# A change to a kernel

A Trainium2 kernel in raw Bass. Each change is traced through the code before it is run; then its result is given, and at the end why.

## The inputs

From the reference program:

~~~python
kernel_name = 'mk_adj_resnorm_d2_adj_r2_12ec9a'
~~~

The reference program's inputs, by name, type and shape:

~~~text
x: float32 [4096, 128]
adj: float32 [4096, 4096]
L0_gnn_gcn_w: float32 [128, 128]
L0_gnn_gcn_b: float32 [128]
L0_gnn_ln_g: float32 [128]
L0_gnn_ln_b: float32 [128]
L0_gnn_w_in: float32 [128, 512]
L0_gnn_conv_w: float32 [256, 4]
L0_gnn_conv_b: float32 [256]
L0_gnn_w_xp: float32 [256, 40]
L0_gnn_w_dt: float32 [8, 256]
L0_gnn_b_dt: float32 [256]
L0_gnn_A_log: float32 [256, 16]
L0_gnn_D_skip: float32 [256]
L0_gnn_w_out: float32 [256, 128]
L1_gnn_x2: float32 [4096, 128]
L1_gnn_eps1: float32 [1]
L1_gnn_eps2: float32 [1]
L1_gnn_W1: float32 [3, 128, 128]
L1_gnn_b1: float32 [3, 128]
L1_gnn_W2: float32 [3, 128, 128]
L1_gnn_b2: float32 [3, 128]
L1_gnn_Wm: float32 [128, 256]
L1_gnn_bm: float32 [128]
~~~

## The kernel

This version passes the check below. Parts that the changes do not touch are left out, as marked.

~~~python
import concourse.bass as bass
from concourse import mybir
from contextlib import ExitStack
F32 = mybir.dt.float32
ALU = mybir.AluOpType
ACT = mybir.ActivationFunctionType
P = 128
N = 4096
D = 128
T = 512
NC = N // T
JT = T // P
G = 2
Q = 32
S = 16
R = 8
KC = 4
HALO = KC - 1
L = 3
NBLK = N // T
RING = 4
SLOTS = 4
SLOTS_C = 3
AHEAD = 2
KEEP = 5
EPS = 1e-5
PIECES = 2
STAGES = 4
MOVES_0 = 2
WARM, WARM_W = 2, 256
LOG_EXP = "natural_log_exp_and_others"
ROW_B = 16
ROW_DT = (0, 64)
XP = 64
XP_ROWS = 16 + 2 * S
PACK = {}
_at = 0
for _n, _w in (("gcn_w", D), ("w_in", 4 * P), ("w_xp", G * (R + 2 * S)), ("w_out", G * D),
               ("W1", L * D), ("W2", L * D), ("Wm", 2 * D),
               ("ln_g", 1), ("ln_b", 1), ("conv_w", G * KC), ("conv_b", G),
               ("D_skip", G), ("A_log", G * S), ("b1", L), ("b2", L)):
    PACK[_n] = (_at, _at + _w)
    _at += _w
PACK_W = _at
def row(what, n, columns):
    return [(what, n, m) for m in columns]
ALL = range(NBLK)
ONE, X, X2, X1, DOUBLE = ("x", "x2"), ("x",), ("x2",), ("x1",), ("x2", "x1")
def mixed(*lists):
    return [b for q in range(max(len(p) for p in lists)) for p in lists for b in p[q:q + 1]]
RAMP = row(X, 0, ALL)
FILL_BLOCKS = row(X, 1, ALL)
FILL = {"gcn": 12, "in_x": 7, "x_proj": 3, "dt": 10}
CHUNK_BLOCKS = [
    [(("x2", "x"), 2, 0)] + row(ONE, 2, ALL[1:]) + row(ONE, 3, ALL[:2]),
    row(ONE, 3, ALL[2:]) + row(ONE, 4, ALL[:4]),
    row(ONE, 4, ALL[4:]) + row(X, 5, ALL[:6]) + row(X1, 2, (0, 1)) + row(X, 5, (6, 7)) + row(X1, 3, (0, 1))
    + row(X, 6, (0,)),
    row(X, 6, (1,)) + row(X1, 4, (0, 1)) + mixed(row(X, 6, ALL[2:]), row(X2, 0, ALL[3:])) + row(DOUBLE, 0, ALL[:3]),
    row(X, 7, (0,)) + row(DOUBLE, 1, (0, 1)) + mixed(row(X, 7, ALL[1:]), row(X2, 1, ALL[4:])) + row(DOUBLE, 1, (2, 3)),
    row(DOUBLE, 5, ALL[:4]) + row(X2, 5, (5, 6)) + row(DOUBLE, 5, (4,)) + row(X2, 5, (7,))
    + row(X1, 2, (2, 3, 4)) + row(X1, 4, (2, 3, 4)) + row(X1, 3, (2, 3, 4)),
    row(DOUBLE, 6, (0,)) + row(X1, 7, (0, 1)) + row(DOUBLE, 6, ALL[1:5]) + row(X2, 6, (6, 7)) + row(DOUBLE, 6, (5,))
    + row(X1, 0, (3, 4, 5)) + row(X1, 1, (4, 5)),
    row(X2, 7, (0, 1)) + row(DOUBLE, 7, ALL[2:6]) + row(X2, 7, (7,)) + row(DOUBLE, 7, (6,))
    + row(X1, 2, (5, 6)) + row(X1, 3, (5, 6)) + row(X1, 4, (5, 6)),
]
AFTER_BLOCKS = row(X1, 0, (6,)) + row(X1, 1, (6,)) + row(X1, 6, (6,)) + row(X1, 5, (5, 6))
TAIL_BLOCKS = [b for n in range(NC) for b in row(X1, n, (NC - 1,))]
X2_ROWS = (2, 3, 4, 0, 1, 5, 6, 7)
X1_FIRST = (0, 1, 5, 6)
SUMS = [("two", 2, (0, 1)), ("two", 3, (0, 1)),
        ("two", 4, (0, 1)), ("two", 0, (0, 1, 2)),
# ... lines 74 to 79 left out
BANK = [bank for bank, _, _ in SUMS]
LOADS = RAMP + FILL_BLOCKS
FIRST = []
for _blocks in CHUNK_BLOCKS:
    FIRST.append(len(LOADS))
    LOADS = LOADS + _blocks
AFTER_AT = len(LOADS)
LOADS = LOADS + AFTER_BLOCKS
TAIL_AT = len(LOADS)
LOADS = LOADS + TAIL_BLOCKS
assert sorted((part, n, m) for what, n, m in LOADS for part in what) == sorted(
    (part, n, m) for part in ("x", "x1", "x2") for n in range(NC) for m in range(NBLK))
def chunk_blocks(c):
    return CHUNK_BLOCKS[c]
def block_steps(blk):
    return [(part, jt) for part in blk[0] for jt in range(JT)]
def blocks_with(part, n):
    return [i for i, blk in enumerate(LOADS) if part in blk[0] and blk[1] == n]
FIRST_OF = {(part, n): blocks_with(part, n)[0] for part in ("x", "x2") for n in range(NC)}
LAST_OF = {(part, n): blocks_with(part, n)[-1] for part in ("x", "x2") for n in range(NC)}
X2_DOUBLE = [n for n in X2_ROWS if LOADS[LAST_OF["x2", n]][0] == DOUBLE]
SUM_OF = {i: next(q for q, (_, n, ms) in enumerate(SUMS) if blk[1] == n and blk[2] in ms)
          for i, blk in enumerate(LOADS) if "x1" in blk[0]}
OPENS = [min(i for i in SUM_OF if SUM_OF[i] == q) for q in range(len(SUMS))]
CLOSES = [max(i for i in SUM_OF if SUM_OF[i] == q) for q in range(len(SUMS))]
assert CLOSES == sorted(CLOSES)
def sum_before(no):
    return max([q for q in range(no) if BANK[q] == BANK[no]], default=-1)
def origin(c):
    return 4
def mlps(c):
    if c == 0:
        return []
    if c < NC - 1:
        return [(c - 1, (25, 27, 29, 31))]
    return [(6, (6, 9, 12, 15)), (7, (22, 24, 26, 28))]
def chain_steps(c):
    table = {}
    def put(unit, half, name, n):
        table.setdefault((unit, half), []).append((name, n))
    put(0, 1, "z", c)
    if c:
        put(1, 1, "out", c - 1)
    for q, halves in mlps(c):
        for l, at in enumerate(halves):
            put(at // 2, at % 2, f"mlp{l}", q)
    if c + 1 < NC:
        at = tuple(2 * origin(c) + q for q in (-2, 4, 9, 12))
        for name, q in zip(("gcn", "in_x", "x_proj", "dt"), at):
            put(q // 2, q % 2, name, c + 1)
    return table
COST = {"z": 2, "out": 2, "in_x": 2}
def spread_blocks(c):
    table = chain_steps(c)
    blocks = range(FIRST[c], FIRST[c] + len(chunk_blocks(c)))
    parts = []
    for i in blocks:
        what, _, m = LOADS[i]
        if what == ONE and m == NBLK - 2:
            parts += [(b, q) for lo in (0, JT) for b in (i, i + 1) for q in range(lo, lo + JT)]
        elif what != ONE or m < NBLK - 2:
            parts += [(i, q) for q in range(len(block_steps(LOADS[i])))]
    assert sorted(parts) == [(i, q) for i in blocks for q in range(len(block_steps(LOADS[i])))]
    fixed = [sum(COST.get(name, 1) for name, _ in table.get((u, h), ())) for u in range(S) for h in range(2)]
    share = (len(parts) + sum(fixed)) / (2 * S)
    done, at, units = 0.0, 0, []
    for slot in range(2 * S):
        done += fixed[slot]
        segment = []
        while at < len(parts) and (done + 0.5 <= share * (slot + 1) or slot == 2 * S - 1):
            i, q = parts[at]
            if segment and segment[-1][0] == i:
                segment[-1] = (i, segment[-1][1], q + 1)
            else:
                segment.append((i, q, q + 1))
            done += 1
            at += 1
        units.append(segment)
    return [[units[2 * u], units[2 * u + 1]] for u in range(S)]
BLOCKS = [spread_blocks(c) for c in range(NC)]
def unit_of(i, q):
    return next(((c, u) for c in range(NC) for u in range(S) for h in range(2)
                 for b, lo, hi in BLOCKS[c][u][h] if b == i and lo <= q < hi), None)
UNIT_OF = {i: unit_of(i, len(block_steps(LOADS[i])) - 1) for i in range(FIRST[0], FIRST[-1] + len(chunk_blocks(NC - 1)))}
def rows_complete(n, part):
    i = LAST_OF[part, n]
    return unit_of(i, block_steps(LOADS[i]).index((part, JT - 1)))
def sums_added(c, unit):
    return sum(1 for i in CLOSES if i in UNIT_OF and UNIT_OF[i] < (c, unit))
def sums_here(c, unit):
    before = (c, unit - 1) if unit else (c - 1, S - 1)
    return [no for no, i in enumerate(CLOSES) if UNIT_OF.get(i) == before]
for _no, _i in enumerate(OPENS):
    if BANK[_no] == "two" and _i in UNIT_OF:
        _c, _u = unit_of(_i, block_steps(LOADS[_i]).index(("x1", 0)))
        assert UNIT_OF[CLOSES[_no]][0] == _c and (_c, _u) >= (_c, 1)
        assert _c == NC - 1 or UNIT_OF[CLOSES[_no]][1] < origin(_c) + 2 or _u > origin(_c) + 5
def two_layer_graph_kernel(nc, blocks, x_d, x2_d, pack_d, w_dt_d, eps1_d, eps2_d, bm_d, gb_d, rows_d, out_d):
    ctx = ExitStack()
    with ctx:
        def sb(name, shape, dt=F32):
            return ctx.enter_context(nc.sbuf_tensor(name, shape, dt))
        def pb(name, shape=(P, T)):
            return ctx.enter_context(nc.psum_tensor(name, list(shape), F32))
        def sem(name):
            return ctx.enter_context(nc.semaphore(name))
        x_s = sb("x_s", [P, N // P, D])
        x2_s = sb("x2_s", [P, N // P, D])
        ring = sb("ring", [P, RING, JT, T])
# ... lines 189 to 191 left out
        dtu = sb("dtu", [P, 2, G, T])
        gate = sb("gate", [P, G, T])
        y = sb("y", [P, 2, G, T])
        bh = sb("bh", [P, 3, G, T])
        prod = sb("prod", [P, 2, G, T])
        spread = sb("spread", [P, SLOTS, T])
# ... lines 198 to 205 left out
        dbc = sb("dbc", [P, T])
        mb = sb("mb", [P, 2, T])
        x1 = sb("x1", [P, KEEP, JT, D])
# ... lines 209 to 215 left out
        A = sb("A", [P, G, S])
# ... lines 217 to 228 left out
        def w(name):
            return pack[:, PACK[name][0]:PACK[name][1]]
# ... lines 231 to 239 left out
        hr4 = hr[:, :].rearrange("p (t n) -> p t n", t=JT)
        r4 = dbc[:, :].rearrange("p (t n) -> p t n", t=JT)
        p_x = pb("p_x")
        p_x2 = pb("p_x2")
        p_two = pb("p_two")
        p_dA = [pb("p_dA0"), pb("p_dA1")]
        p_h = pb("p_h", (P, G, T))
        p_m = pb("p_m")
        p_m4 = p_m[:, :].rearrange("p (t n) -> p t n", t=JT)
        gb_tiles = gb[:, :].rearrange("p (t n) -> p t n", t=1).to_broadcast([P, JT, D])
        bm_tiles = bm[:, :].rearrange("p (t n) -> p t n", t=1).to_broadcast([P, JT, D])
        def both(row):
            return row.rearrange("p (g t) -> p g t", g=1).to_broadcast([P, G, T])
        s_pack, s_wdt, s_consts_in = sem("s_pack"), sem("s_wdt"), sem("s_consts_in")
        s_xs = [sem(f"s_xs{i}") for i in range(NBLK)]
        s_x2s = [sem(f"s_x2s{i}") for i in range(NBLK)]
        s_zero, s_A, s_idle = sem("s_zero"), sem("s_A"), sem("s_idle")
        s_wx3, s_scales, s_one_row = (sem(n) for n in ("s_wx3", "s_scales", "s_one_row"))
        s_bxzp, s_win, s_bias = (sem(n) for n in ("s_bxzp", "s_win", "s_bias"))
        s_tile = [sem(f"s_tile{i}") for i in range(PIECES * JT)]
        s_blk = [sem(f"s_blk{i}") for i in range(RING)]
        s_blk_used = sem("s_blk_used")
        s_rows, s_dA = sem("s_rows"), sem("s_dA")
        s_spread = [sem(f"s_spread{i}") for i in range(SLOTS)]
        s_spread_C = [sem(f"s_spread_C{i}") for i in range(SLOTS_C)]
        s_bmul, s_scan, s_cmul = sem("s_bmul"), sem("s_scan"), sem("s_cmul")
        s_state, s_acc = sem("s_state"), sem("s_acc")
        s_px, s_px2, s_ax, s_ax2 = (sem(n) for n in ("s_px", "s_px2", "s_ax", "s_ax2"))
        s_h0, s_gcn, s_gb, s_relu, s_hst, s_hrs, s_norm, s_turn, s_h = (sem(n) for n in (
            "s_h0", "s_gcn", "s_gb", "s_relu", "s_hst", "s_hrs", "s_norm", "s_turn", "s_h"))
        s_xc, s_halo, s_xcopy, s_xcv, s_tap, s_conv, s_u = (sem(n) for n in (
            "s_xc", "s_halo", "s_xcopy", "s_xcv", "s_tap", "s_conv", "s_u"))
        s_z, s_zcopy, s_gate = sem("s_z"), sem("s_zcopy"), sem("s_gate")
        s_dbcp, s_xpart, s_xsum, s_dbc = (sem(n) for n in ("s_dbcp", "s_xpart", "s_xsum", "s_dbc"))
        s_dtp, s_abs, s_sp, s_dtsum, s_dt, s_dtu, s_yinit = (sem(n) for n in (
            "s_dtp", "s_abs", "s_sp", "s_dtsum", "s_dt", "s_dtu", "s_yinit"))
        s_ysum, s_yg, s_o, s_r, s_stats, s_rv, s_shift, s_x1 = (sem(n) for n in (
            "s_ysum", "s_yg", "s_o", "s_r", "s_stats", "s_rv", "s_shift", "s_x1"))
        s_mm2, s_mr2, s_res0, s_res1, s_two_add = (sem(n) for n in ("s_mm2", "s_mr2", "s_res0", "s_res1", "s_two_add"))
        s_l, s_f, s_mg, s_fr, s_fst, s_fv, s_fin, s_fin_dve = (sem(n) for n in (
            "s_l", "s_f", "s_mg", "s_fr", "s_fst", "s_fv", "s_fin", "s_fin_dve"))
        s_out = [sem(f"s_out{i}") for i in range(STAGES)]
        def wait(eng, s, value):
            if value > 0:
                eng.wait_ge(s, value)
        def filled(i):
            return s_blk[i % RING], 16 * (i // RING + (i % RING >= PIECES))
        def sum_bank(no):
            return {"two": p_two, "x": p_x, "x2": p_x2}[BANK[no]]
        def stage(k):
            return dtu[:, k % STAGES // 2, k % 2, :].rearrange("p (t n) -> p t n", t=JT)
        def last_r(k):
            return prod[:, k % 4 // 2, k % 2, :].rearrange("p (t n) -> p t n", t=JT)
        def fcount(k, l):
            done = 0
            for t in range(NC + 5):
                for ll in (2, 1, 0):
                    kk = t - 1 - ll
                    if 0 <= kk < NC:
                        done += 1
                        if (kk, ll) == (k, l):
                            return done
            return 0
        def normalise(eng, k, tiles, part, s_done):
            if k >= STAGES:
                eng.wait_ge(s_out[k % STAGES], 16 * (k // STAGES))
            eng.wait_ge(s_fv, 2 * part + 2)
            for q in tiles:
                last = eng.tensor_scalar(stage(k)[:, q, :], last_r(k)[:, q, :], mv[:, k % 4, q, 0:1],
                                         rstd[:, k % 4, q:q + 1], ALU.subtract, ALU.mult)
            last.then_inc(s_done, 1)
        def end_parts(k):
            if not 0 <= k < NC:
                return []
            if k < NC - 1:
                return [(k, slice(0, JT))]
            return [(k, slice(0, JT // 2)), (k + 1, slice(JT // 2, JT))]
        def sums_of_y(i):
            return (S - 1) * (i // S) + min(i % S + 1, S - 1) if i >= 0 else 0
        def layer_bank(l):
            return (p_dA[0][:, :], p_dA[1][:, :], p_h[:, 0, :])[l]
        def merge_bank(part):
            return (p_h[:, 1, :], p_m[:, :])[part % 2].rearrange("p (t n) -> p t n", t=JT)
        block = ctx.enter_context(nc.Block())
        @block.sync
        def _(sp_):
            def load(i):
                _, n, m = LOADS[i]
                wait(sp_, s_blk_used, i - RING + 1)
                sp_.dma_start(ring[:, i % RING, :, :], blocks[n, m]).then_inc(s_blk[i % RING], 16)
            for i in range(PIECES):
                for jt in range(JT):
                    sp_.dma_start(ring[:, i, jt, :], blocks[0, i, :, jt]).then_inc(s_tile[JT * i + jt], 16)
            for k in range(PIECES, NBLK):
                load(k)
            for row in ROW_DT:
                sp_.dma_start(w_dt[row:row + R + 1, :], w_dt_d).then_inc(s_wdt, 16)
            sp_.dma_start(scale1[:, :], eps1_d).then_inc(s_consts_in, 16)
            sp_.dma_start(scale2[:, :], eps2_d).then_inc(s_consts_in, 16)
# ... lines 339 to 359 left out
        def _(pe):
            def first(i, part, jt):
                _, n, m = LOADS[i]
                bank, tiles, s_taken, taken = ((p_x, x_s, s_ax, n) if part == "x" else
                                               (p_x2, x2_s, s_ax2, X2_ROWS.index(n)))
                opens = jt == 0 and i == FIRST_OF[part, n]
                closes = jt == JT - 1 and i == LAST_OF[part, n]
                if opens:
                    wait(pe, s_taken, taken)
                if part == "x2" and jt == 0 and i < FIRST[1]:
                    pe.wait_ge(s_x2s[m], 16)
                return pe.matmul(bank[:, :], tiles[:, JT * m + jt, :], ring[:, i % RING, jt, :],
                                 start=opens, stop=closes)
            def second(i, jt, chunk, unit):
# ... lines 374 to 379 left out
                if opens:
# ... lines 381 to 385 left out
                    else:
                        pe.wait_ge(s_zcopy, G * (chunk + 1))
                        if unit > origin(chunk) and chunk + 1 < NC:
                            pe.wait_ge(s_dtu, G * (chunk + 1) + 1)
                return pe.matmul(sum_bank(no)[:, :], x1[:, m % KEEP, jt, :], ring[:, i % RING, jt, :],
                                 start=opens, stop=closes)
            def block_part(i, lo, hi, chunk=NC - 1, unit=S):
                steps = block_steps(LOADS[i])
                if lo == 0 and i >= PIECES:
                    pe.wait_ge(*filled(i))
                for q in range(lo, hi):
                    part, jt = steps[q]
                    last = second(i, jt, chunk, unit) if part == "x1" else first(i, part, jt)
                    if q == len(steps) - 1:
                        last.then_inc(s_blk_used, 1)
                    elif part in ("x", "x2") and jt == JT - 1 and i == LAST_OF[part, LOADS[i][1]]:
                        last.then_inc(s_px if part == "x" else s_px2, 1)
            def adjacency(c, unit, half):
                for i, lo, hi in BLOCKS[c][unit][half]:
                    block_part(i, lo, hi, c, unit)
            def step(name, n):
                if name == "gcn":
# ... lines 408 to 412 left out
                    for t in range(JT):
                        last = pe.matmul(p_m4[:, t, :], ax[:, n % 2, P * t:P * (t + 1)], gcn_w, start=True, stop=True)
                    last.then_inc(s_gcn, 1)
                elif name == "in_x":
                    pe.wait_ge(s_h, n + 1)
                    if n == 0:
                        pe.wait_ge(s_h0, 1)
                        pe.wait_ge(s_win, 1)
                    pe.matmul(p_m[:, :], w_in[:, 0:P], hr[:, :], start=True, stop=True).then_inc(s_xc, 1)
                    wait(pe, s_zcopy, G * n)
                    if n >= 1:
                        pe.wait_ge(s_two_add, 1 + sums_added(n - 1, origin(n - 1) + 2))
                    pe.matmul(p_two[:, :], w_in[:, P:2 * P], hr[:, :], start=True, stop=True).then_inc(s_xc, 1)
                elif name == "z":
                    pe.wait_ge(s_dtu, G * (n + 1))
                    wait(pe, s_res0, n - 1)
                    pe.matmul(p_m[:, :], w_in[:, P * G:P * (G + 1)], hr[:, :], start=True, stop=True).then_inc(s_z, 1)
                    pe.wait_ge(s_two_add, 1 + sums_added(n, 0))
                    pe.matmul(p_two[:, :], w_in[:, P * (G + 1):P * (G + 2)], hr[:, :],
                              start=True, stop=True).then_inc(s_z, 1)
                elif name == "x_proj":
                    pe.wait_ge(s_u, G * (n + 1))
# ... lines 435 to 437 left out
                elif name == "dt":
                    pe.wait_ge(s_dbc, n + 1)
                    for g, bank in ((1, p_two), (0, p_m)):
                        rows = slice(ROW_DT[g], ROW_DT[g] + R + 1)
                        pe.matmul(bank[:, :], w_dt[rows, P * g:P * (g + 1)], dbc[rows, :],
                                  start=True, stop=True).then_inc(s_dtp, 1)
                elif name == "out":
                    pe.wait_ge(s_yg, n + 1)
# ... lines 446 to 454 left out
                elif name == "mlp0":
                    pe.wait_ge(s_ax2, n + 1)
                    if n < 6:
                        pe.wait_ge(s_dtu, G * (n + 3))
                    elif n == 6:
                        pe.wait_ge(s_r, NC - 1)
                    else:
                        pe.wait_ge(s_res0, n)
                    pe.matmul(p_m[:, :], W2[:, 0, :], ax2[:, n % 2, :], start=True, stop=True).then_inc(s_mm2, 1)
                elif name in ("mlp1", "mlp2"):
                    l = int(name[3])
                    pe.wait_ge(s_mr2, L * n + l)
                    pe.matmul(p_m[:, :], W2[:, l, :], mb[:, (l - 1) % 2, :], start=True, stop=True).then_inc(s_mm2, 1)
                elif name == "mlp3":
                    pe.wait_ge(s_mr2, L * n + L)
                    for t in range(JT):
                        last = pe.matmul(p_m4[:, t, :], mb[:, 0, P * t:P * (t + 1)], Wm[:, 1, :],
                                         start=True, stop=True)
                    last.then_inc(s_mm2, 1)
            pe.wait_ge(s_idle, 1)
            for _ in range(WARM):
                pe.matmul(p_m[:, 0:WARM_W], sq[:, 0:P], sq[:, 0:WARM_W], start=True, stop=True)
            for k in range(NBLK):
                if k:
                    pe.wait_ge(s_xs[k], 16)
                if k < PIECES:
                    for jt in range(JT):
                        pe.wait_ge(s_tile[JT * k + jt], 32 if k == 0 and jt < 2 else 16)
                        block_part(k, jt, jt + 1)
                else:
                    block_part(k, 0, JT)
            pe.wait_ge(s_pack, 16)
            for q in range(2 * G):
                last = pe.matmul(p_h[:, 1, q:q + 1], w_in[:, P * q:P * (q + 1)], w("ln_b"), start=True, stop=True)
            last.then_inc(s_bxzp, 1)
            pe.wait_ge(s_wx3, 1)
            pe.wait_ge(s_wdt, 32)
            tile = 0
            for name in ("gcn", "in_x", "x_proj", "dt"):
                step(name, 0)
                for _ in range(FILL.get(name, 0)):
                    block_part(NBLK + tile // JT, tile % JT, tile % JT + 1)
                    tile += 1
            assert tile == JT * len(FILL_BLOCKS)
            for c in range(NC):
                table = chain_steps(c)
                for unit in range(S):
                    for half in range(2):
                        for name, n in table.get((unit, half), ()):
                            step(name, n)
                        adjacency(c, unit, half)
            block_part(AFTER_AT, 0, JT)
            step("out", NC - 1)
            for i in range(AFTER_AT + 1, TAIL_AT):
                block_part(i, 0, JT)
            for t in range(NC + 5):
                if t < NC:
                    block_part(TAIL_AT + t, 0, JT)
                if 0 <= t - 4 < NC:
                    k = t - 4
                    pe.wait_ge(s_f, fcount(k, 2))
                    for part, tiles in end_parts(k):
                        wait(pe, s_fr, part - 1)
                        for jt in range(JT)[tiles]:
                            last = pe.matmul(merge_bank(part)[:, jt, :], sq[:, P * jt:P * (jt + 1)], Wm[:, 0, :],
                                             start=True, stop=True)
                        last.then_inc(s_mg, 1)
                for l, src in ((2, ax[:, 1, :]), (1, hr[:, :]), (0, None)):
                    k = t - 1 - l
                    if 0 <= k < NC:
# ... lines 525 to 527 left out
                        else:
                            pe.wait_ge(s_two_add, SUM_OF[TAIL_AT + k] + 2)
                            wait(pe, s_f, fcount(k - 1, 0))
                            moving = acc2[:, T * k:T * (k + 1)]
                        pe.matmul(layer_bank(l), W1[:, l, :], moving, start=True, stop=True).then_inc(s_l, 1)
        @block.scalar
        def _(act):
            def decay(c, unit):
                i = S * c + unit
                if unit == 0:
                    act.wait_ge(s_dt, G * (c + 1))
                for g in range(G):
                    wait(act, s_scan, G * (i - 1) + g + 1)
                    act.activation(p_dA[g][:, :], dt_[:, c % 2, g, :], ACT.Exp,
                                   scale=A[:, g, unit:unit + 1]).then_inc(s_dA, 1)
            def spread_row(i):
                c, unit = i // S, i % S
                if unit == 0:
                    act.wait_ge(s_rows, 16 * (c + 1))
                wait(act, s_bmul, i - SLOTS + 1)
                act.dma_start(spread[:, i % SLOTS, :],
                              rows_d[c % 2, unit:unit + 1, :].to_broadcast([P, T])).then_inc(s_spread[i % SLOTS], 16)
            def spread_row_C(i):
                c, unit = i // S, i % S
                if unit == 0:
                    act.wait_ge(s_rows, 16 * (c + 1))
                wait(act, s_cmul, i - SLOTS_C + 1)
                act.dma_start(spread_C[:, i % SLOTS_C, :], rows_d[c % 2, S + unit:S + unit + 1, :].to_broadcast([P, T])
                              ).then_inc(s_spread_C[i % SLOTS_C], 16)
            def take_x(n):
                if LOADS[LAST_OF["x", n]][0] == ONE:
                    act.wait_ge(s_px, n - 1)
                else:
                    act.wait_ge(s_blk_used, LAST_OF["x", n] + 1)
                wait(act, s_gcn, n - 1)
                act.activation(ax[:, n % 2, :], p_x[:, :], ACT.Copy).then_inc(s_ax, 1)
            def take_x2(n):
                q = X2_ROWS.index(n)
                if LOADS[LAST_OF["x2", n]][0][-1] == "x2":
                    act.wait_ge(s_blk_used, LAST_OF["x2", n] + 1)
                else:
                    act.wait_ge(s_px2, 1 + X2_DOUBLE.index(n))
                wait(act, s_mm2, 4 * (q - 2) + 1)
                act.activation(ax2[:, q % 2, :], p_x2[:, :], ACT.Copy).then_inc(s_ax2, 1)
            def step(name, n):
                b = n % 2
                if name == "norm":
                    act.wait_ge(s_hst, 2 * n + 2)
                    act.activation(rstd[:, 2 + b, :], mv[:, 2 + b, :, 1], ACT.Ln, bias=eps_t[:, :]).then_inc(s_hrs, 1)
                    act.wait_ge(s_hrs, 4 * n + 1)
                    act.activation(rstd[:, 2 + b, :], rstd[:, 2 + b, :], ACT.Exp, scale=-0.5).then_inc(s_hrs, 1)
                    act.wait_ge(s_hrs, 4 * n + 2)
                    act.activation(nrstd_h[:, :], rstd[:, 2 + b, :], ACT.Copy, scale=-1.0).then_inc(s_hrs, 1)
                    act.wait_ge(s_hrs, 4 * n + 3)
                    for t in range(JT):
                        last = act.activation(shift_h[:, t:t + 1], mv[:, 2 + b, t, 0:1], ACT.Copy,
                                              scale=nrstd_h[:, t:t + 1])
                    last.then_inc(s_hrs, 1)
                    act.wait_ge(s_hrs, 4 * n + 4)
                    for t in range(JT):
                        last = act.activation(sq4[:, t, :], sq4[:, t, :], ACT.Identity,
                                              bias=shift_h[:, t:t + 1], scale=rstd[:, 2 + b, t:t + 1])
                    last.then_inc(s_norm, 1)
                elif name == "moves":
                    act.wait_ge(s_turn, n + 1)
                    wait(act, s_z, G * n)
                    for q in range(P // Q if n else MOVES_0):
                        for r in range(P // Q):
                            last = act.activation(hr4[Q * r:Q * (r + 1), :, Q * q:Q * (q + 1)],
                                                  turned[Q * q:Q * (q + 1), :, Q * r:Q * (r + 1)], ACT.Copy)
                    last.then_inc(s_h, 1)
                elif name == "in_x":
                    if n == 0:
# ... lines 601 to 619 left out
                elif name == "silu":
                    wait(act, s_dtu, G * n)
                    wait(act, s_yinit, G * n)
                    for g, bank in ((0, p_m), (1, p_two)):
# ... lines 624 to 630 left out
                elif name == "x_part":
                    act.wait_ge(s_dbcp, n + 1)
                    act.activation(sq[0:XP_ROWS, :], p_m[XP:XP + XP_ROWS, :], ACT.Copy).then_inc(s_xpart, 1)
                elif name == "rows":
                    act.wait_ge(s_xsum, n + 1)
                    act.dma_start(rows_d[b], dbc[ROW_B:ROW_B + 2 * S, :]).then_inc(s_rows, 16)
                    act.activation(dbc[ROW_DT[1]:ROW_DT[1] + R + 1, :], dbc[0:R + 1, :], ACT.Copy).then_inc(s_dbc, 1)
                elif name == "softplus":
                    for q, (g, bank) in enumerate(((1, p_two), (0, p_m))):
# ... lines 640 to 679 left out
            def steps_of(c):
                table = {}
                def put(unit, name, n):
                    table.setdefault(unit, []).append((name, n))
                put(0, "z", c)
                if c:
                    put(2, "x1", c - 1)
                if c == NC - 1:
                    put(2, "silu_gate", c)
                    put(2, "log_exp", c)
                for q, halves in mlps(c):
                    for l, at in enumerate(halves[:L]):
                        put(at // 2, f"mlp{l}", q)
                if c + 1 < NC:
                    o = origin(c)
                    put(o - 1, "norm", c + 1)
                    put(o, "moves", c + 1)
                    put(o + 2, "in_x", c + 1)
                    put(o + 3, "silu", c + 1)
                    put(o + 3, "silu_gate", c)
                    put(o + 3, "log_exp", c)
                    put(o + 4, "x_part", c + 1)
                    put(o + 5, "rows", c + 1)
                    put(o + 6, "softplus", c + 1)
                    put(o + 7, "dt_copy", c + 1)
                    put(o + 7, "y_init", c + 1)
                return table
# ... lines 707 to 713 left out
                elif k > 4:
                    act.wait_ge(*filled(k - 3))
                act.dma_start(x_s[:, JT * k:JT * (k + 1), :], x_d[k]).then_inc(s_xs[k], 16)
            act.dma_start(pack[:, :], pack_d).then_inc(s_pack, 16)
            act.preload_act_table_set(LOG_EXP)
            act.wait_ge(s_pack, 16)
            act.activation(A[:, :, :], w("A_log").rearrange("p (g s) -> p g s", g=G), ACT.Exp).then_inc(s_A, 1)
            act.wait_ge(s_A, 1)
            act.activation(A[:, :, :], A[:, :, :], ACT.Copy, scale=-1.0).then_inc(s_A, 1)
            take_x(0)
            for name in ("norm", "moves", "in_x", "silu", "log_exp", "x_part", "rows", "softplus", "dt_copy", "y_init"):
                step(name, 0)
                if name == "norm":
                    act.wait_ge(s_scales, 1)
                if name == "softplus":
                    for i in range(AHEAD):
                        spread_row(i)
            act.wait_ge(s_A, 2)
            for i in range(SLOTS_C):
                spread_row_C(i)
                if AHEAD + i < SLOTS:
                    spread_row(AHEAD + i)
            decay(0, 0)
            for c in range(NC):
                table = steps_of(c)
                for unit in range(S):
                    i = S * c + unit
                    if unit < S - 1:
                        decay(c, unit + 1)
                    elif c + 1 < NC:
                        decay(c + 1, 0)
                    if i + SLOTS < S * NC:
                        spread_row(i + SLOTS)
                    if i and i - 1 + SLOTS_C < S * NC:
                        spread_row_C(i - 1 + SLOTS_C)
                    if c == 0 and unit == 0:
                        take_x(1)
                    for name, n in table.get(unit, ()):
                        step(name, n)
                    for n in range(NC):
                        if n >= 2 and rows_complete(n, "x") == (c, unit):
                            take_x(n)
                        if rows_complete(n, "x2") == (c, unit):
                            take_x2(n)
            step("x1", NC - 1)
            for t in range(NC + 5):
                for l, dst in ((2, sq[:, :]), (1, ax[:, 1, :]), (0, hr[:, :])):
# ... lines 761 to 775 left out
        def _(dve):
            def scans(c, unit):
                i = S * c + unit
                dve.wait_ge(s_bmul, i + 1)
                wait(dve, s_cmul, i)
                if unit == 0:
                    wait(dve, s_yg, c)
                wait(dve, s_state, min(i, S * (NC - 1)))
                for g in range(G):
                    dve.wait_ge(s_dA, G * i + g + 1)
                    first = 0.0 if c == 0 else state[:, unit, g:g + 1]
                    dve.tensor_tensor_scan(p_h[:, g, :], p_dA[g][:, :], bh[:, i % 3, g, :], first,
                                           ALU.mult, ALU.add).then_inc(s_scan, 1)
            def times_C(c, unit):
                i = S * c + unit
# ... lines 791 to 794 left out
                if c < NC - 1:
                    dve.tensor_copy(state[:, unit, :], p_h[:, :, T - 1]).then_inc(s_state, 1)
                if unit < S - 1:
                    dve.tensor_tensor(prod[:, i % 2, :, :], p_h[:, :, :], both(spread_C[:, i % SLOTS_C, :]),
                                      ALU.mult).then_inc(s_cmul, 1)
                    return
                b = c % 2
                dve.wait_ge(s_state, min(i + 1, S * (NC - 1)))
                dve.tensor_tensor(p_h[:, :, :], p_h[:, :, :], both(spread_C[:, i % SLOTS_C, :]),
                                  ALU.mult).then_inc(s_cmul, 1)
                dve.wait_ge(s_cmul, i + 1)
                dve.wait_ge(s_acc, sums_of_y(i))
                dve.tensor_tensor(p_h[:, :, :], p_h[:, :, :], y[:, b, :, :], ALU.add).then_inc(s_ysum, 1)
                dve.wait_ge(s_ysum, c + 1)
                dve.wait_ge(s_gate, c + 1)
                dve.tensor_tensor(y[:, b, :, :], p_h[:, :, :], gate[:, :, :], ALU.mult).then_inc(s_yg, 1)
            def taps(n, g):
                bank = (p_m, p_two)[g]
                dve.wait_ge(s_xcv, G * n + g + 1)
                for k in range(KC - 1):
                    if k:
                        dve.wait_ge(s_tap, (KC - 2) * (G * n + g) + k)
                    dve.scalar_tensor_tensor(out=bank[:, :], in0=xcv[:, g, k:k + T], scalar=conv_w[:, g, k:k + 1],
                                             in1=bank[:, :], op0=ALU.mult, op1=ALU.add
                                             ).then_inc(s_tap if k < KC - 2 else s_conv, 1)
            def add_sum(no):
                n = SUMS[no][1]
                dve.wait_ge(s_blk_used, CLOSES[no] + 1)
                dve.tensor_tensor(acc2[:, T * n:T * (n + 1)], sum_bank(no)[:, :], acc2[:, T * n:T * (n + 1)],
                                  ALU.add).then_inc(s_two_add, 1)
            def statistics(src, s_st, n):
                for t in range(JT):
                    last = dve.bn_stats(bn6[:, t, :], src[:, t, :])
                last.then_inc(s_st, 1)
                dve.wait_ge(s_st, 2 * n + 1)
            def aggregate(s_st, b):
                for t in range(JT):
                    last = dve.bn_aggr(mv[:, b, t, :], bn6[:, t, :])
                return last
            def step(name, n):
                b = n % 2
                if name == "stats":
                    dve.wait_ge(s_gcn, n + 1)
                    dve.scalar_tensor_tensor(out=p_m4, in0=gb_tiles, scalar=-1.0, in1=p_m4,
                                             op0=ALU.mult, op1=ALU.max).then_inc(s_gb, 1)
                    dve.wait_ge(s_gb, n + 1)
                    dve.tensor_tensor(sq4, p_m4, gb_tiles, ALU.add).then_inc(s_relu, 1)
                    dve.wait_ge(s_relu, n + 1)
                    for t in range(JT):
                        last = dve.bn_stats(bn6[:, t, :], sq4[:, t, :])
                    last.then_inc(s_hst, 1)
                    dve.wait_ge(s_hst, 2 * n + 1)
                    for t in range(JT):
                        last = dve.bn_aggr(mv[:, 2 + b, t, :], bn6[:, t, :])
                    last.then_inc(s_hst, 1)
                elif name == "turn":
                    dve.wait_ge(s_norm, n + 1)
                    wait(dve, s_h, n)
                    dve.transpose(turned[:, :, :].rearrange("p t n -> p (t n)"), sq[:, :]).then_inc(s_turn, 1)
                elif name == "moves":
                    dve.wait_ge(s_turn, n + 1)
                    for q in range(MOVES_0, P // Q):
                        for r in range(P // Q):
                            last = dve.tensor_copy(hr4[Q * r:Q * (r + 1), :, Q * q:Q * (q + 1)],
                                                   turned[Q * q:Q * (q + 1), :, Q * r:Q * (r + 1)])
                    last.then_inc(s_h0, 1)
                elif name in ("taps0", "taps1"):
                    taps(n, int(name[4]))
                elif name == "x_sum":
# ... lines 864 to 869 left out
                    dve.scalar_tensor_tensor(out=dbc[0:XP_ROWS, :], in0=p_m[0:XP_ROWS, :], scalar=one_row[0:XP_ROWS, :],
                                             in1=sq[0:XP_ROWS, :], op0=ALU.add, op1=ALU.add).then_inc(s_xsum, 1)
                elif name == "dt_sum":
                    dve.wait_ge(s_sp, n + 1)
# ... lines 874 to 876 left out
                elif name == "dtu":
                    dve.wait_ge(s_u, G * (n + 1))
                    for q, (g, bank) in enumerate(((1, p_two), (0, p_m))):
                        dve.wait_ge(s_dt, G * n + q + 1)
                        dve.tensor_tensor(dtu[:, b, g, :], bank[:, :], u[:, g, :], ALU.mult).then_inc(s_dtu, 1)
                elif name == "out":
                    dve.wait_ge(s_o, n + 1)
# ... lines 884 to 897 left out
            def steps_of(c):
                table = {}
                def put(unit, place, name, n):
                    table.setdefault((unit, place), []).append((name, n))
                if c:
                    put(2, 0, "out", c - 1)
                for q, halves in mlps(c):
                    unit = halves[L] // 2
                    put(min(unit + 1, S - 1), int(unit == S - 1), "mlp3", q)
                if c + 1 < NC:
                    o = origin(c)
                    put(o - 1, 0, "stats", c + 1)
                    put(o, 0, "turn", c + 1)
                    put(o + 3, 0, "taps0", c + 1)
                    put(o + 3, 1, "taps1", c + 1)
                    put(o + 5, 0, "x_sum", c + 1)
                    put(o + 7, 0, "dt_sum", c + 1)
                    put(o + 7, 1, "dtu", c + 1)
                return table
            dve.memset(sq[:, :], 0.0).then_inc(s_idle, 1)
            dve.memset(eps_t[:, :], EPS)
            dve.wait_ge(s_pack, 16)
            dve.wait_ge(s_bxzp, 1)
            dve.tensor_scalar(w_in, w_in, w("ln_g"), None, ALU.mult).then_inc(s_win, 1)
            dve.tensor_copy(b_xz[:, :], p_h[:, 1, 0:2 * G]).then_inc(s_bias, 1)
            dve.wait_ge(s_bias, 1)
            for g in range(G):
                last = dve.scalar_tensor_tensor(out=b_cv[:, g:g + 1], in0=b_xz[:, g:g + 1],
                                                scalar=conv_w[:, g, HALO:KC], in1=conv_b[:, g:g + 1],
                                                op0=ALU.mult, op1=ALU.add)
            last.then_inc(s_bias, 1)
            dve.wait_ge(s_consts_in, 64)
            dve.tensor_scalar(scale1[:, :], scale1[:, :], 1.0, 1.0, ALU.add, ALU.add)
            dve.tensor_scalar(scale2[:, :], scale2[:, :], 1.0, 1.0, ALU.add, ALU.add).then_inc(s_scales, 1)
            dve.wait_ge(s_two_add, 1)
            for name in ("stats", "turn", "moves", "taps0", "taps1", "x_sum", "dt_sum", "dtu"):
                step(name, 0)
            for c in range(NC):
                table = steps_of(c)
                for unit in range(S):
                    scans(c, unit)
                    for no in sums_here(c, unit):
                        add_sum(no)
                    for name, n in table.get((unit, 0), ()):
                        step(name, n)
                    times_C(c, unit)
                    for name, n in table.get((unit, 1), ()):
                        step(name, n)
            for no in sums_here(NC, 0):
                add_sum(no)
            add_sum(SUM_OF[AFTER_AT])
            step("out", NC - 1)
            for no in range(SUM_OF[AFTER_AT + 1], SUM_OF[TAIL_AT]):
# ... lines 951 to 953 left out
            tiles = resid[:, JT * (NC - 1):JT * NC, :]
            dve.tensor_tensor(tiles, tiles, x1[:, (NC - 1) % KEEP, :, :], ALU.add).then_inc(s_res1, 1)
            for t in range(NC + 4):
                if t < NC:
# ... lines 958 to 967 left out
                        last = dve.bn_stats(bn6[:, q, :], last_r(k)[:, q, :])
                    last.then_inc(s_fst, 1)
                    dve.wait_ge(s_fst, 2 * part + 1)
                    for q in range(JT)[tiles]:
                        last = dve.bn_aggr(mv[:, k % 4, q, :], bn6[:, q, :])
                    last.then_inc(s_fst, 1)
            normalise(dve, NC - 2, range(JT), NC - 2, s_fin_dve)
            normalise(dve, NC - 1, range(JT // 2, JT), NC, s_fin_dve)
        @block.gpsimd
        def _(pool):
            def times_B(i):
                c, unit = i // S, i % S
                if unit == 0:
                    pool.wait_ge(s_dtu, G * (c + 1))
                wait(pool, s_scan, G * (i - 2))
                pool.wait_ge(s_spread[i % SLOTS], 16 * (i // SLOTS + 1))
                pool.tensor_tensor(bh[:, i % 3, :, :], both(spread[:, i % SLOTS, :]), dtu[:, c % 2, :, :],
                                   ALU.mult).then_inc(s_bmul, 1)
            def add_product(i):
                c, unit = i // S, i % S
                if unit == 0:
                    pool.wait_ge(s_yinit, G * (c + 1))
                pool.wait_ge(s_cmul, i + 1)
                wait(pool, s_acc, sums_of_y(i - 1))
                pool.tensor_tensor(y[:, c % 2, :, :], y[:, c % 2, :, :], prod[:, i % 2, :, :],
                                   ALU.add).then_inc(s_acc, 1)
            def step(name, n):
                if name == "resid":
                    pool.wait_ge(s_x1, n + 1)
                    tiles = resid[:, JT * n:JT * (n + 1), :]
                    if n in X1_FIRST:
                        pool.wait_ge(s_consts_in, 64)
                        pool.tensor_tensor(tiles, bm_tiles, x1[:, n % KEEP, :, :], ALU.add).then_inc(s_res1, 1)
                    else:
                        pool.wait_ge(s_res0, X2_ROWS.index(n) + 1)
                        pool.tensor_tensor(tiles, tiles, x1[:, n % KEEP, :, :], ALU.add).then_inc(s_res1, 1)
            pool.memset(xcv[:, :, 0:HALO], 0.0)
            pool.memset(one_row[:, :], 0.0)
            pool.memset(wx3[:, :, :], 0.0).then_inc(s_zero, 1)
            pool.wait_ge(s_zero, 1)
            pool.affine_select(out=one_row[:, :], in_=one_row[:, :], compare_op=ALU.not_equal, fill=1.0,
                               base=-R, pattern=[[0, 1]], channel_multiplier=1).then_inc(s_one_row, 1)
            pool.memset(acc2[:, :], 0.0).then_inc(s_two_add, 1)
            pool.wait_ge(s_pack, 16)
            pool.tensor_copy(wx3[:, :, 0:R], w_xp[:, :, 0:R])
            pool.tensor_copy(wx3[:, :, ROW_B:ROW_B + S], w_xp[:, :, R:R + S])
            pool.tensor_copy(wx3[:, :, ROW_B + S:ROW_B + 2 * S], w_xp[:, :, R + S:R + 2 * S]).then_inc(s_wx3, 1)
            for i in range(AHEAD):
                times_B(i)
            for c in range(NC):
                for unit in range(S):
                    i = S * c + unit
                    if unit:
                        add_product(i - 1)
                    if i + AHEAD < S * NC:
                        times_B(i + AHEAD)
                    if unit == 5 and c:
                        step("resid", c - 1)
            for k in range(NC - 2):
                normalise(pool, k, range(JT), k, s_fin)
            normalise(pool, NC - 1, range(JT // 2), NC - 1, s_fin)
def kernel(**inputs):
    import numpy as np
# ... lines 1031 to 1033 left out
    def rows(m):
        m = m.reshape(m.shape[0], -1)
        return m.reshape(-1, P, m.shape[1]).transpose(1, 0, 2).reshape(P, -1)
# ... lines 1037 to 1054 left out
    d = {k: nc.dram_tensor(k, v.shape, F32, kind="ExternalInput").ap() for k, v in arrays.items()}
    out = nc.dram_tensor("out_tiles", (NC, P, JT, D), F32, kind="ExternalOutput").ap()
    def spread(ap):
        return ap.rearrange("(a n) -> a n", a=1).to_broadcast([P, ap.shape[0]])
    rows_d = nc.dram_tensor("bc_rows", (2, 2 * S, T), F32, kind="Internal").ap()
# ... lines 1060 to 1065 left out
~~~

## The check

Each version is built for the chip and then run in the instruction-level simulator with its race detector on. The run must end, and the outputs must be finite and agree with the reference within bounds. A version can fail by a data race, a semaphore race, a deadlock, NaN or inf, wrong values, a read of memory that it has not written, or a refusal by the build. The simulator fills memory that was never written with NaN and refuses most reads of bytes that still belong to an earlier tile.

## Change 1, to the kernel above

~~~diff
--- before.py
+++ after.py
@@ -50,12 +50,11 @@
     return [b for q in range(max(len(p) for p in lists)) for p in lists for b in p[q:q + 1]]
 RAMP = row(X, 0, ALL)
 FILL_BLOCKS = row(X, 1, ALL)
-FILL = {"gcn": 12, "in_x": 7, "x_proj": 3, "dt": 10}
+FILL = {"gcn": 10, "in_x": 7, "x_proj": 3, "dt": 12}
 CHUNK_BLOCKS = [
     [(("x2", "x"), 2, 0)] + row(ONE, 2, ALL[1:]) + row(ONE, 3, ALL[:2]),
     row(ONE, 3, ALL[2:]) + row(ONE, 4, ALL[:4]),
-    row(ONE, 4, ALL[4:]) + row(X, 5, ALL[:6]) + row(X1, 2, (0, 1)) + row(X, 5, (6, 7)) + row(X1, 3, (0, 1))
-    + row(X, 6, (0,)),
+    row(ONE, 4, ALL[4:]) + row(X, 5, ALL) + row(X1, 2, (0, 1)) + row(X, 6, (0,)) + row(X1, 3, (0, 1)),
     row(X, 6, (1,)) + row(X1, 4, (0, 1)) + mixed(row(X, 6, ALL[2:]), row(X2, 0, ALL[3:])) + row(DOUBLE, 0, ALL[:3]),
     row(X, 7, (0,)) + row(DOUBLE, 1, (0, 1)) + mixed(row(X, 7, ALL[1:]), row(X2, 1, ALL[4:])) + row(DOUBLE, 1, (2, 3)),
     row(DOUBLE, 5, ALL[:4]) + row(X2, 5, (5, 6)) + row(DOUBLE, 5, (4,)) + row(X2, 5, (7,))
@@ -124,7 +123,7 @@
         for l, at in enumerate(halves):
             put(at // 2, at % 2, f"mlp{l}", q)
     if c + 1 < NC:
-        at = tuple(2 * origin(c) + q for q in (-2, 4, 9, 12))
+        at = tuple(2 * origin(c) + q for q in (-2, 4, 10, 13))
         for name, q in zip(("gcn", "in_x", "x_proj", "dt"), at):
             put(q // 2, q % 2, name, c + 1)
     return table
@@ -265,8 +264,8 @@
         s_bmul, s_scan, s_cmul = sem("s_bmul"), sem("s_scan"), sem("s_cmul")
         s_state, s_acc = sem("s_state"), sem("s_acc")
         s_px, s_px2, s_ax, s_ax2 = (sem(n) for n in ("s_px", "s_px2", "s_ax", "s_ax2"))
-        s_h0, s_gcn, s_gb, s_relu, s_hst, s_hrs, s_norm, s_turn, s_h = (sem(n) for n in (
-            "s_h0", "s_gcn", "s_gb", "s_relu", "s_hst", "s_hrs", "s_norm", "s_turn", "s_h"))
+        s_pick, s_row_0, s_h0, s_gcn, s_gb, s_relu, s_hst, s_hrs, s_norm, s_turn, s_h = (sem(n) for n in (
+            "s_pick", "s_row_0", "s_h0", "s_gcn", "s_gb", "s_relu", "s_hst", "s_hrs", "s_norm", "s_turn", "s_h"))
         s_xc, s_halo, s_xcopy, s_xcv, s_tap, s_conv, s_u = (sem(n) for n in (
             "s_xc", "s_halo", "s_xcopy", "s_xcv", "s_tap", "s_conv", "s_u"))
         s_z, s_zcopy, s_gate = sem("s_z"), sem("s_zcopy"), sem("s_gate")
@@ -316,6 +315,7 @@
             return [(k, slice(0, JT // 2)), (k + 1, slice(JT // 2, JT))]
         def sums_of_y(i):
             return (S - 1) * (i // S) + min(i % S + 1, S - 1) if i >= 0 else 0
+        pick = x1[0:XP_ROWS, 0, 0, :]
         def layer_bank(l):
             return (p_dA[0][:, :], p_dA[1][:, :], p_h[:, 0, :])[l]
         def merge_bank(part):
@@ -492,6 +492,9 @@
             tile = 0
             for name in ("gcn", "in_x", "x_proj", "dt"):
                 step(name, 0)
+                if name == "dt":
+                    pe.wait_ge(s_pick, 2)
+                    pe.matmul(p_h[:, 0, :], pick, dbc[0:XP_ROWS, :], start=True, stop=True).then_inc(s_row_0, 1)
                 for _ in range(FILL.get(name, 0)):
                     block_part(NBLK + tile // JT, tile % JT, tile % JT + 1)
                     tile += 1
@@ -932,6 +935,11 @@
             dve.wait_ge(s_two_add, 1)
             for name in ("stats", "turn", "moves", "taps0", "taps1", "x_sum", "dt_sum", "dtu"):
                 step(name, 0)
+            dve.wait_ge(s_row_0, 1)
+            dve.wait_ge(s_dtu, G)
+            for g in range(G):
+                last = dve.tensor_tensor(bh[:, 0, g, :], p_h[:, 0, :], dtu[:, 0, g, :], ALU.mult)
+            last.then_inc(s_bmul, 1)
             for c in range(NC):
                 table = steps_of(c)
                 for unit in range(S):
@@ -1007,12 +1015,17 @@
             pool.wait_ge(s_zero, 1)
             pool.affine_select(out=one_row[:, :], in_=one_row[:, :], compare_op=ALU.not_equal, fill=1.0,
                                base=-R, pattern=[[0, 1]], channel_multiplier=1).then_inc(s_one_row, 1)
+            pool.memset(pick, 0.0).then_inc(s_pick, 1)
+            pool.wait_ge(s_pick, 1)
+            pool.affine_select(out=pick, in_=pick, compare_op=ALU.not_equal, fill=1.0, base=-ROW_B,
+                               pattern=[[0, D]], channel_multiplier=1).then_inc(s_pick, 1)
             pool.memset(acc2[:, :], 0.0).then_inc(s_two_add, 1)
             pool.wait_ge(s_pack, 16)
             pool.tensor_copy(wx3[:, :, 0:R], w_xp[:, :, 0:R])
             pool.tensor_copy(wx3[:, :, ROW_B:ROW_B + S], w_xp[:, :, R:R + S])
             pool.tensor_copy(wx3[:, :, ROW_B + S:ROW_B + 2 * S], w_xp[:, :, R + S:R + 2 * S]).then_inc(s_wx3, 1)
-            for i in range(AHEAD):
+            pool.wait_ge(s_bmul, 1)
+            for i in range(1, AHEAD):
                 times_B(i)
             for c in range(NC):
                 for unit in range(S):
~~~

### Trace

1. The diff, hunk by hunk.
 - `FILL`: gcn 12→10, dt 10→12. `CHUNK_BLOCKS[2]`: the X row 5 blocks become contiguous, and X1 row 3 now follows X 6 block 0.
 - `chain_steps`: x_proj moves from slot 17 to 18 and dt from slot 20 to 21.
 - Two semaphores are added, `s_pick` and `s_row_0`.
 - `pick` is a view of `x1[0:48, 0, 0, :]`.
 - PE gains a matmul into `p_h[:, 0, :]` after the prologue's dt.
 - DVE gains two multiplies into `bh[:, 0]`, with an increment of `s_bmul`.
 - Pool gains a memset and a select that build `pick`. It waits for `s_bmul` 1, and its prologue `times_B` starts at 1.

2. `FILL`. 10+7+3+12 = 32 = JT·8, so the assert on `tile` holds. The fill tiles are still taken in order, and each ring load waits on `s_blk_used`. No cycle appears.

3. Chunk 2 order. The block set is unchanged, so the sorted assert over `LOADS` holds. The parts are 4·8 + 8·4 + 8 + 4 + 8 = 84. The fixed cost is 13, and the share is 97/32 = 3.031.
 - x row 5 ends at part 63. With 9 fixed before it, 72.5/3.031 = 23.9, which is slot 23, unit 11.
 - X1 row 2 opens at part 64: 73.5/3.031 = 24.2, slot 24, unit 12. That exceeds `origin(_c) + 5` = 9, so the assert holds.
 - X 6 opens at part 72 and needs `take_x(5)`, which ACT runs in unit 11. `s_gcn` 4 comes from gcn(3) in slot 6.
 - X1 row 3 opens near slot 28 and closes in unit 15. The add for row 2 sits at DVE unit 14 and does not depend on PE's later work. The add for row 3 comes after `scans(3, 0)`. z(3) waits for `1 + sums_added(3, 0)` = 3, which that add supplies.
 Part of `second` is left out, so its exact opening wait is not shown.

4. x_proj and dt moved later. Could ACT wait for x_proj in unit 8 while PE, in slots 16–17, waits for a take that ACT runs only after that step? And likewise for dt, with slot 20 and unit 10?
 - c=0: x row 2 closes at part 55, about slot 22, well past both places.
 - c=1, share 2.90625: x row 3 closes at part 39. 46.5 ≤ 16·2.90625 = 46.5 puts it in slot 15, unit 7. x row 4 opens in slot 19. x2 row 3 closes at part 47, slot 19, taken in unit 9; x2 row 4 opens in slot 20. Unit 9 `"rows"` waits only on DVE's x_sum, which needs slot 18.
 - c=2: x2 row 4 closes in slot 12, x row 5 in slot 23.
 - c=3: x row 6 closes in slot 22. c=4 closes its x row later still.
 - c=5, share 3.156: x2 row 5 closes at part 51, slot 18, taken in unit 9. No further x2 row opens in that chunk.
 - c=6: x2 row 6 closes about slot 22.
 No row closes and reopens inside the dangerous slots, and decay for the next unit is issued before the blocking step. No deadlock is found there.

5. `pick`. The Pool memset increments `s_pick` to 1, Pool waits for it, and the select brings it to 2. PE waits for 2. The select fills 1.0 where `p - 16 == 0`, so only row `ROW_B` is one. All 48×128 values are written before the read. The first real x1 row 0 comes through "out" 0 in chunk 1, after this matmul on PE.

6. The matmul. lhsT is [48,128], rhs is `dbc[0:48, :]` of [48,512], and the output is one 2 KiB bank of 512 fp32 values. The dt step has waited for `s_dbc`, whose ACT copy followed `s_xsum`, so rows 0–47 are written. The output is dbc row 16 on every partition, the same row as `rows_d[0, 0]`. Values agree up to matmul rounding. Earlier `p_h` use was in the other bank, `p_h[:, 1, ...]`. `scans(0, 0)` writes `p_h[:, 0]` only after `s_bmul` 1, that is, after the multiplies read it.

7. DVE multiplies. Each has one PSUM input and one SBUF input, which is legal. `s_row_0` 1 and `s_dtu` 2 order both operands. Only the second increments; the queue is strict FIFO. `bh[:, 0]` is next written by `times_B(3)`, after `s_scan` 2.

8. Pool's `times_B(1)` has no `s_dtu` wait, since unit is 1. Is dtu ready? `s_bmul` 1 was posted by DVE after `dve.wait_ge(s_dtu, G)`, so yes. The wait also orders Pool's later increments after DVE's, so no two increments of `s_bmul` compete. Everything the DVE prologue needs from Pool is issued before the wait, so there is no cycle.

9. What went with the removed `times_B(0)`? It contained `pool.wait_ge(s_spread[i % SLOTS], 16 * (i // SLOTS + 1))`, i.e. `s_spread[0]` ≥ 16. ACT still issues `spread_row(0)` in `for i in range(AHEAD)`, a DMA into `spread[:, 0, :]`. The next writer of that slot is `spread_row(4)`, issued at c=0, unit 0, after `wait(act, s_bmul, i - SLOTS + 1)`, i.e. `s_bmul` ≥ 1. Previously the first `s_bmul` increment proved that load 0 had landed. Now DVE posts it from `s_row_0` and `s_dtu`, neither of which depends on load 0.

10. Does another wait order loads 0 and 4? ACT's `decay(0, 1)` waits on `s_scan` 1 and 2. Those need `s_bmul` 1, dA, and nothing from `spread`. `spread_row(1..3)` use other slots and semaphores, and `spread_row_C` uses another buffer. `s_spread[0]` is first waited on at `times_B(4)`, for 32, after load 4 is issued. Both DMAs leave the ACT queue, but the Trainium skill's DMA page says two DMAs through the same engine or queue are not ordered: a later one may finish its write first, and only the completion semaphore orders them. Two writes to `spread[:, 0, :]` are therefore unordered. On a late landing, slot 0 could hold B row 0 where row 4 is expected.

11. The count for `s_spread[0]` still works: 32 needs both loads whole, so `times_B(4)` cannot pass early. The fault is the write pair itself.

12. Forecast. The schedule, the shapes and the new matmul path close. The surviving fault is the write-after-write on spread slot 0, left when the only `s_spread[0]` ≥ 16 wait went away. In time, load 0 will usually have landed long before load 4 starts, so values would likely be right. A detector that follows semaphores should report a data race; one that takes a queue's DMAs as ordered would let it pass.

Verdict before the run: it fails with a data race (chance of passing: 30 in 100).

### Result

The version failed with a data race.

~~~text
RaceCondition: Single-core race (core 0)
WRITE(spread) without proper synchronization with prior op WRITE(spread) that updates s_spread0 to 16, but this WRITE only waited on s_spread0 >= 0. Both are SDMA packets (numbered per (queue, engine) ring, over the whole run, in the order their producers registered them): prior is packets on HWDGE queue of Activation (qActDynamicHW) engines 0,1,2,3,4,5,6,7,8,9,10,11,12,13,14,15 (#11 on engine 0); current is packets on HWDGE queue of Activation (qActDynamicHW) engines 0,1,2,3,4,5,6,7,8,9,10,11,12,13,14,15 (#18 on engine 0): same ring (engine 0), but no packet from #11 up to (not including) #18 [cut]
Prior Instruction I-2005 : ACT DMACopy wait:S[s_rows]>=16 out=[dt.float32@spread_set:[[2048, 128], [1, 512]]] in=[dt.float32@bc_rows_set:[[0, 128], [1, 512]]] queue=qActDynamicHW mode=Copy oob_is_err=True cce_op=AluOpType.bypass single_packet=False ant_dge_precooked=True  update:S[s_spread0]+=16
Current Instruction I-2028 : ACT DMACopy wait:S[s_bmul]>=1 out=[dt.float32@spread_set:[[2048, 128], [1, 512]]] in=[dt.float32@bc_rows_set+2048:[[0, 128], [1, 512]]] queue=qActDynamicHW mode=Copy oob_is_err=True cce_op=AluOpType.bypass single_packet=False ant_dge_precooked=True  update:S[s_spread0]+=16
~~~

## Trying a fix

Steps 9 and 10 found this fault. I-2005 is `spread_row(0)`, which brings `s_spread0` to 16; I-2028 is `spread_row(4)`, held only by `s_bmul` 1. The repair must wait for load 0's full count before load 4; ACT, which issues both, is the nearest place.

~~~diff
--- before.py
+++ after.py
@@ -549,4 +549,6 @@
                     act.wait_ge(s_rows, 16 * (c + 1))
                 wait(act, s_bmul, i - SLOTS + 1)
+                if i == SLOTS:
+                    act.wait_ge(s_spread[0], 16)
                 act.dma_start(spread[:, i % SLOTS, :],
                               rows_d[c % 2, unit:unit + 1, :].to_broadcast([P, T])).then_inc(s_spread[i % SLOTS], 16)
~~~

Load 4 now starts after load 0 has landed, and its own 16 come after the wait, so `times_B(4)` still counts 32. ACT's later DMA into `rows_d[0]` also follows load 0's read. Load 0 needs only `s_rows`, so no cycle arises, and the new product keeps not waiting for it. The remaining risk is a second fault in the moved schedule or in left-out lines that the early stop hid. Chance of passing: 87 in 100.

The patched version passed the check.

The pass confirms that load 4 now follows load 0 and that no further fault stops this schedule in the simulator; the patched version was not run on a chip. The patch cures the fault. ACT is held until load 0 lands, and load 0 still has no reader. A wait is therefore not the only possible repair, as the try had it: leaving out load 0 but keeping its `s_rows` wait ahead of load 1, and lowering the counts on `s_spread[0]` by its 16, would also remove the pair. A DVE wait before its `s_bmul` post would also order the pair, but would hold up the new product.

## Why change 1 failed

The deciding rule is on the Trainium skill's DMA page: on one queue a later DMA's write is not ordered after an earlier DMA's write, and waiting for the first DMA's full completion count is what orders them. In the kernel before the change, `times_B(0)` waited for load 0 and then posted the first `s_bmul`, so that count also proved the landing. By the same page a chip may be harmed too: a late row 0 could overwrite row 4. That was not run on a chip.

The trace in hindsight. Steps 9 and 10 decided it, and both hold.

The result settles step 12's doubt for this pair: sharing a ring did not make the checker take these two DMAs as ordered. Within one ring, a write after an earlier write is not ordered. Step 12's remark that values would likely be right is a guess and was not run. Step 3 leaves the opening wait in `second` open because those lines are left out; the pass of the patched version covers them in the simulator only.

To carry over. When a consumer of a DMA-filled slot is replaced by another path, check whether its load went too; if the load stays, the removed wait may also have been what let the slot's next load follow the first safely. A shared progress count posted by the new producer proves that the load landed only if that producer's post is itself ordered after the landing.
